# A change to a kernel

A Trainium2 kernel in Tile for eight cores. Each change is traced through the code before it is run; then its result is given, and at the end why.

## The inputs

From the reference program:

~~~python
kernel_name = 'mk_flamingo_gated_d1_seqx_r4_fb8cf6'
~~~

The reference program's inputs, by name, type and shape, before any split over the cores:

~~~text
x: bfloat16 [16, 256, 512]
ctx_2048: bfloat16 [16, 256, 512]
g_xattn: bfloat16 [1]
g_ffn: bfloat16 [1]
L0_xattn_ssm_kernel: bfloat16 [32, 512]
L0_xattn_D: bfloat16 [32]
L0_ffn_conv_w: bfloat16 [512, 2]
L0_ffn_Wq: bfloat16 [512, 256]
L0_ffn_Wk: bfloat16 [512, 256]
L0_ffn_Wv: bfloat16 [512, 512]
L0_ffn_Wg: bfloat16 [512, 512]
L0_ffn_router_w: bfloat16 [16, 32, 2]
L0_ffn_Wout: bfloat16 [512, 512]
~~~

## The kernel

This version passes the check below.

~~~python
import ml_dtypes
import numpy as np
import concourse.bass as bass
import concourse.tile as tile
from concourse import mybir
F32 = mybir.dt.float32
I32 = mybir.dt.int32
BF16 = mybir.dt.bfloat16
F16 = mybir.dt.float16
ACT = mybir.ActivationFunctionType
ALU = mybir.AluOpType
AX = mybir.AxisListType
P = 128
L = 512
NH = 4
NB = 16
EPS = 1e-5
ORDER = (1, 2, 3, 0)
DORDER = (1, 2, 3, 0, 4)
class Buf:
    def __init__(self, tag=None, cap=0, make=None, fifo=False):
        self.tag, self.cap, self.make, self.fifo = tag, cap, make, fifo
        self.tile = None
        self.users = []
    def __getitem__(self, k):
        return self.tile[k]
class Op:
    __slots__ = ("eng", "dur", "fn", "deps", "outs", "bufs", "n", "rank", "ready", "end", "left", "lat", "head")
class Plan:
    def __init__(self):
        self.ops, self.wr, self.rd = [], {}, {}
    def op(self, eng, dur, fn, r=(), w=(), touch=(), after=(), lat=0, head=0):
        o = Op()
        o.eng, o.dur, o.fn, o.n, o.lat, o.head = eng, dur, fn, len(self.ops), lat, head
        deps = set(after)
        for k in r:
            if k in self.wr:
                deps.add(self.wr[k])
        for k in w:
            if k in self.wr:
                deps.add(self.wr[k])
            deps.update(self.rd.get(k, ()))
        for k in r:
            self.rd.setdefault(k, []).append(o)
        for k in w:
            self.wr[k] = o
            self.rd[k] = []
        o.deps = deps
        o.bufs = {k[0] if isinstance(k, tuple) else k for k in (*r, *w, *touch)}
        o.bufs = {b for b in o.bufs if isinstance(b, Buf) and b.tag}
        for b in o.bufs:
            b.users.append(o)
        self.ops.append(o)
        return o
    def run(self, bias, look):
        ops = self.ops
        for o in ops:
            o.outs, o.left, o.ready = [], len(o.deps), 0
        for o in ops:
            for d in o.deps:
                d.outs.append(o)
        def gap(a, b):
            return a.lat + (GAP_SAME.get(a.eng, 0) if a.eng == b.eng else GAP)
        for o in reversed(ops):
            o.rank = o.dur + max([gap(o, q) + q.rank for q in o.outs], default=o.lat)
        prio = {o: o.rank - bias * o.head for o in ops}
        free, slots, alive, left = {}, {}, {}, {}
        for o in ops:
            for b in o.bufs:
                slots.setdefault(b.tag, [0] * b.cap)
                left[b] = len(b.users)
        order_of = {}
        for o in ops:
            for b in sorted(o.bufs, key=id):
                if b.fifo and b not in order_of.setdefault(b.tag, []):
                    order_of[b.tag].append(b)
        ready = {o for o in ops if not o.left}
        out = []
        while ready:
            best = {}
            for o in ready:
                t = max(free.get(o.eng, 0), o.ready)
                ok = True
                for b in o.bufs:
                    if b not in alive:
                        fr = slots[b.tag]
                        if not fr or (b.fifo and order_of[b.tag][0] is not b):
                            ok = False
                            break
                        t = max(t, min(fr) + GAP)
                if ok:
                    best.setdefault(o.eng, []).append((t, o))
            assert best, "no operation can be placed: " + str(len(ready))
            pick = None
            for eng, c in best.items():
                t0 = min(t for t, _ in c)
                t, o = max((e for e in c if e[0] <= t0 + look), key=lambda e: (prio[e[1]], -e[1].n))
                if pick is None or t < pick[0]:
                    pick = (t, o)
            t, o = pick
            ready.remove(o)
            for b in o.bufs:
                if b not in alive:
                    fr = slots[b.tag]
                    fr.remove(min(fr))
                    if b.fifo:
                        order_of[b.tag].pop(0)
                    alive[b] = 0
                left[b] -= 1
                alive[b] = max(alive[b], t + o.dur)
                if not left[b]:
                    slots[b.tag].append(alive[b])
            o.end = t + o.dur
            free[o.eng] = o.end
            out.append(o)
            for q in o.outs:
                q.left -= 1
                q.ready = max(q.ready, o.end + gap(o, q))
                if not q.left:
                    ready.add(q)
        assert len(out) == len(ops)
        return out
PE, AC, DV, PL, DM, IN = "pe", "act", "dve", "pool", "dma", "in"
GAP = 180
GAP_SAME = {DV: 130, AC: 180, PL: 150, PE: 0}
BIAS = 9000
LOOK = 100
POOL_Z2 = (1, 2)
POOL_M1 = (0, 1)
def input_shard_spec():
    core = ("core_a", "core_b", "hbm")
    return {
        "x": (None, core, None),
        "ctx_2048": (None, core, None),
        "L0_xattn_ssm_kernel": (core, None),
        "L0_xattn_D": (core,),
    }
def _consts():
    p = np.arange(P)
    b = p % NB
    j = p // NB
    eye = np.eye(P, dtype=np.float32)
    same = j[:, None] == j[None, :]
    mask = (same & (b[:, None] <= b[None, :])).astype(np.float32)
    mask64 = np.concatenate([mask[:64, :64], mask[64:, 64:]], 0)
    tri = (p[::-1, None] <= p[None, :]).astype(np.float32)
    blk = p[:, None] // 32 == p[None, :] // 32
    cen = eye - blk.astype(np.float32) / 32.0
    sel = (p[:, None] // 32 == np.arange(4)[None, :]).astype(np.float32)
    inv = 1.0 / 10000.0 ** (np.arange(0, 16, 2, dtype=np.float32) / 16.0)
    ang = b[:, None].astype(np.float32) * inv[None, :]
    cos, sin = np.cos(ang), np.sin(ang)
    cc = np.concatenate([cos, cos], 1)
    ss = np.concatenate([-sin, sin], 1)
    lp1 = (b[:, None] + 1).astype(np.float32)
    return np.concatenate([eye, eye, tri, mask, cen, cc, ss, sel, -sel, lp1, eye[::-1], mask64], 1).astype(np.float16)
C_TRI, C_MASK, C_CEN, C_CC, C_SS, C_SEL, C_LP, C_FLIP, C_M64 = 256, 384, 512, 640, 656, 672, 680, 681, 809
def kernel(tc, ins, outs):
    nc = tc.nc
    x, ctx = ins["x"], ins["ctx_2048"]
    out = outs[0]
    cst = _consts()
    NC_ = cst.shape[1]
    ctab = nc.inline_tensor(cst)
    itab = nc.inline_tensor(np.eye(P, dtype=np.float32).astype(ml_dtypes.bfloat16))
    kpad = nc.dram_tensor("kpad", [1, 2 * P], BF16)
    with tc.tile_pool(name="const", bufs=1) as cp, \
            tc.tile_pool(name="work", bufs=2) as wp, \
            tc.tile_pool(name="small", bufs=3) as sp, \
            tc.tile_pool(name="psx", bufs=1, space=bass.MemoryType.PSUM) as px:
        def bank(tag, cap, dt=F32, n=512, fifo=False):
            return Buf("ps_" + tag, cap, lambda: px.tile([P, n], dt, tag=tag, bufs=cap, name=tag), fifo)
        def work(name, shape, dt=F16, cap=2, fifo=False):
            return Buf(name, cap, lambda: wp.tile([P] + shape, dt, tag=name, bufs=cap, name=name), fifo)
        ctx_sb = cp.tile([P, NH, L], BF16, name="ctx_sb")
        x_sb = cp.tile([P, NH, L], BF16, name="x_sb")
        zer = cp.tile([1, P], BF16, name="zer")
        cb = cp.tile([P, NC_], F16, name="cb")
        toep = cp.tile([P, NH, L], F16, name="toep")
        toepr = cp.tile([P, NH, L], BF16, name="toepr")
        dvec = cp.tile([P, NH], BF16, name="dvec")
        gv = cp.tile([P, 2], BF16, name="gv")
        wqk = cp.tile([P, 4, 512], BF16, name="wqk")
        wv = cp.tile([P, 4, 512], BF16, name="wv")
        wg = cp.tile([P, 4, 512], BF16, name="wg")
        wo = cp.tile([P, 4, 512], BF16, name="wo")
        cw = cp.tile([P, 4, 2], BF16, name="cw")
        rwc = cp.tile([P, 4, 2], BF16, name="rwc")
        ka = ins["L0_xattn_ssm_kernel"][:, :]
        kp = kpad[:, :]
        def row_view(t, h, n=1):
            return t[:, 8 * h:8 * h + 8, :].rearrange("b j l -> j b l")
        def load_w(eng, dst, name):
            eng.dma_start(out=dst, in_=ins[name][:, :].rearrange("(t p) n -> p t n", p=P))
        def load_toep(eng, h):
            if h:
                src = bass.AP(ka.tensor, ka.offset + h * L - (P - 1), [[1, P], [1, L]])
                eng.dma_start(out=toepr[:, h, :], in_=src)
            else:
                eng.dma_start(out=toepr[:, h, P:], in_=bass.AP(ka.tensor, ka.offset + 1, [[1, P], [1, L - P]]))
                eng.dma_start(out=toepr[:, h, 0:P], in_=bass.AP(kp.tensor, kp.offset + 1, [[1, P], [1, P]]))
        h0 = ORDER[0]
        identb = cp.tile([P, P], BF16, name="identb")
        nc.scalar.dma_start(out=ctx_sb[:, h0, :], in_=row_view(ctx, h0))
        nc.sync.dma_start(out=identb[:], in_=itab[:, :])
        load_toep(nc.sync, h0)
        nc.scalar.dma_start(out=x_sb[:, h0, :], in_=row_view(x, h0))
        nc.sync.dma_start(out=cb[:], in_=ctab[:, :])
        nc.gpsimd.dma_start(out=dvec[:], in_=ins["L0_xattn_D"][:].partition_broadcast(P))
        nc.gpsimd.dma_start(out=gv[:, 0:1], in_=ins["g_xattn"][:].partition_broadcast(P))
        nc.gpsimd.dma_start(out=gv[:, 1:2], in_=ins["g_ffn"][:].partition_broadcast(P))
        nc.gpsimd.memset(zer[:], 0.0)
        nc.gpsimd.dma_start(out=kp[:, 0:P], in_=zer[:])
        nc.gpsimd.dma_start(out=kp[:, P:2 * P], in_=ka[0:1, 0:P])
        load_w(nc.sync, wv[:], "L0_ffn_Wv")
        h = ORDER[1]
        nc.sync.dma_start(out=ctx_sb[:, h, :], in_=row_view(ctx, h))
        nc.sync.dma_start(out=x_sb[:, h, :], in_=row_view(x, h))
        load_toep(nc.sync, h)
        nc.sync.dma_start(out=rwc[:], in_=ins["L0_ffn_router_w"][:, :, :].rearrange("(t a) d r -> (a d) t r", a=4))
        nc.sync.dma_start(out=cw[:], in_=ins["L0_ffn_conv_w"][:, :].rearrange("(t p) k -> p t k", p=P))
        load_w(nc.sync, wqk[:, :, 0:256], "L0_ffn_Wq")
        load_w(nc.sync, wqk[:, :, 256:512], "L0_ffn_Wk")
        load_w(nc.sync, wg[:], "L0_ffn_Wg")
        for h in ORDER[2:]:
            nc.sync.dma_start(out=ctx_sb[:, h, :], in_=row_view(ctx, h))
            nc.sync.dma_start(out=x_sb[:, h, :], in_=row_view(x, h))
            load_toep(nc.sync, h)
        load_w(nc.sync, wo[:], "L0_ffn_Wout")
        ieye = cb[:, 0:256]
        ident = cb[:, 0:128]
        tri = cb[:, C_TRI:C_TRI + P]
        flip = cb[:, C_FLIP:C_FLIP + P]
        maskb = cb[:, C_MASK:C_MASK + P]
        mask64 = cb[:, C_M64:C_M64 + 64]
        ccb = cb[:, C_CC:C_CC + 16]
        ssb = cb[:, C_SS:C_SS + 16]
        lp1 = cp.tile([P, 1], F32, name="lp1")
        dvf = cp.tile([P, NH], F32, name="dvf")
        tg = cp.tile([P, 2], F32, name="tg")
        mhalf = cp.tile([P, 1], F32, name="mhalf")
        qn = cp.tile([P, 4, NH, L], F16, name="qn")
        cwf = cp.tile([P, 4, 2], F32, name="cwf")
        dg = cp.tile([P, 2, 4, P], F16, name="dg")
        w2 = cp.tile([P, 2, 4, 16], F16, name="w2")
        wvc = cp.tile([P, 4, 512], F16, name="wvc")
        cenb = cp.tile([P, P], BF16, name="cenb")
        rsel = cp.tile([P, 4, 2, 4], BF16, name="rsel")
        wvT = cp.tile([P, 4, 512], BF16, name="wvT")
        xtp = [cp.tile([P, 4, 8, 17], F16, name="xtp%d" % c) for c in range(NH)]
        every = {c: [cp.tile([P, 8, w], BF16, name="every%d_%d" % (c, i)) for i in range(512 // w)]
                 for c in ORDER for w in (256 if c == ORDER[-1] else 512,)}
        plan = Plan()
        V, S, G, T = nc.vector, nc.scalar, nc.gpsimd, nc.tensor
        head = [0]
        def op(eng, dur, fn, r=(), w=(), touch=(), after=(), lat=0):
            def emit(o):
                for b in o.bufs:
                    if b.tile is None:
                        b.tile = b.make()
                fn()
            return plan.op(eng, dur, emit, r, w, touch, after, lat, head[0])
        def arrives(ns, *keys):
            plan.op("in%d" % len(plan.ops), ns, lambda o: None, (), keys)
        for i, (h, tc_, tx, tt) in enumerate(zip(ORDER, (2900, 6700, 11600, 12700), (4000, 7200, 12000, 13200), (3400, 7500, 12400, 13700))):
            arrives(tc_, ("ctx", h))
            arrives(tx, ("x", h))
            arrives(tt, ("toepr", h))
        arrives(2300, "identb")
        arrives(4700, "cb")
        arrives(3900, "dvec")
        arrives(6300, "gv")
        arrives(6200, "wv")
        arrives(7800, "rwc")
        arrives(8000, "cw")
        arrives(9600, "wqk")
        arrives(11200, "wg")
        arrives(15200, "wo")
        op(DV, 70, lambda: V.tensor_copy(dvf[:], dvec[:]), ["dvec"], ["dvf"])
        op(AC, 95, lambda: S.activation(tg[:], gv[:], ACT.Tanh), ["gv"], ["tg"])
        op(PL, 41, lambda: G.memset(mhalf[:], -0.5), [], ["mhalf"])
        op(PL, 124, lambda: G.tensor_copy(lp1[:], cb[:, C_LP:C_LP + 1]), ["cb"], ["lp1"])
        def newton(v, n, y):
            a = work("nwa%d" % n, [n], F32, 3)
            op(DV, 80, lambda: V.tensor_scalar(y[:].bitcast(I32), v[:].bitcast(I32), -0.5, 0x5F3759DF, ALU.mult, ALU.add), [v], [y])
            for _ in range(3):
                op(DV, 80, lambda: V.tensor_tensor(a[:], y[:], y[:], ALU.mult), [y], [a])
                op(DV, 80, lambda: V.scalar_tensor_tensor(a[:], a[:], -0.5, v[:], ALU.mult, ALU.mult), [a, v], [a])
                op(DV, 80, lambda: V.scalar_tensor_tensor(y[:], a[:], 1.5, y[:], ALU.add, ALU.mult), [a, y], [y])
        def ln(src, srckey, i, touch=()):
            s6, mv, v, y = work("s6", [6], F32, 3), work("mv", [2], F32, 4), work("v1", [1], F32, 3), work("r1", [1], F32, 4)
            op(DV, 600, lambda: V.bn_stats(s6[:], src()), [srckey], [s6])
            op(DV, 75, lambda: V.bn_aggr(mv[:], s6[:]), [s6], [mv])
            op(DV, 70, lambda: V.tensor_scalar(v[:], mv[:, 1:2], EPS, None, ALU.add), [mv], [v])
            if i in (0, NH - 1):
                newton(v, 1, y)
            else:
                op(PL, 505, lambda: G.tensor_tensor(y[:], v[:], mhalf[:], ALU.pow), [v, "mhalf"], [y])
            return mv, y
        def toeplitz(i, h):
            t0 = work("t0", [P], F16, 2)
            op(DV, 135, lambda: V.tensor_tensor(t0[:], toepr[:, h, 0:P], tri, ALU.mult), [("toepr", h), "cb"], [t0])
            op(DV, 263, lambda: V.scalar_tensor_tensor(toep[:, h, 0:P], flip, dvf[:, h:h + 1], t0[:], ALU.mult, ALU.add),
               [t0, "dvf", "cb"], [("toep", h, 0)])
            if i:
                op(PL, 443, lambda: G.tensor_copy(toep[:, h, P:L], toepr[:, h, P:L]), [("toepr", h)], [("toep", h, 1)])
            else:
                op(DV, 169, lambda: V.tensor_copy(toep[:, h, P:L], toepr[:, h, P:L]), [("toepr", h)], [("toep", h, 1)])
        def qprep(i, h):
            mv, y = ln(lambda: x_sb[:, h, :], ("x", h), i)
            rs = work("rs", [1], F32, 3)
            op(DV, 130, lambda: V.tensor_scalar(rs[:], y[:], tg[:, 0:1], None, ALU.mult), [y, "tg"], [rs])
            op(DV, 323, lambda: V.tensor_scalar(qn[:, 0, h, :], x_sb[:, h, :], mv[:, 0:1], rs[:], ALU.subtract, ALU.mult),
               [("x", h), mv, rs], [("q", h, 0)])
            for d in range(1, 4):
                if i == 0:
                    rp = bank("m", 4)
                    def f1(d=d, rp=rp):
                        T.matmul(rp[:], ieye[:, 16 * d:16 * d + P], qn[:, 0, h, :], start=True, stop=True)
                    def f2(d=d, rp=rp):
                        S.copy(qn[:, d, h, :], rp[:])
                    op(PE, 263, f1, [("q", h, 0), "cb"], [rp])
                    op(AC, 478, f2, [rp], [("q", h, d)])
                else:
                    def f3(d=d):
                        k = 16 * d
                        nc.sync.dma_start(out=qn[0:P - k, d, h, :], in_=qn[k:P, 0, h, :])
                        nc.sync.dma_start(out=qn[P - k:P, d, h, :], in_=qn[0:k, 0, h, :])
                    op(DM, 1100, f3, [("q", h, 0)], [("q", h, d)], lat=2000)
        xs = {}
        def xattn(i, h):
            cr = work("cr", [L], BF16, 3, True)
            ca = ctx_sb[:, h, :]
            back = bass.AP(ca.tensor, ca.offset + P - 1, [list(ca.ap[0]), [P, 4], [-1, P]])
            eng, o, dur = (G, PL, 550) if i else (V, DV, 202)
            op(o, dur, lambda: eng.tensor_copy(cr[:].rearrange("p (k c) -> p k c", k=4), back), [("ctx", h)], [cr])
            tp = bank("t", 1, BF16, 1024)
            def transp():
                tpv = tp[:, 0:768].rearrange("p (k c) -> p k c", k=4)
                for k in range(4):
                    src = cr[:, P * k:P * k + P]
                    T.transpose(tpv[:, k, 0:128], src, identb[:])
                    T.transpose(tpv[:, k, 128:192], src, identb[:, 0:64])
            op(PE, 400, transp, [cr, "identb"], [tp])
            cT = work("cT", [4, 192], F16, 2, True)
            op(AC, 691, lambda: S.copy(cT[:], tp[:, 0:768].rearrange("p (k c) -> p k c", k=4)), [tp], [cT])
            kv = work("kv", [5, 4, P], F16, 2, True)
            for d in DORDER:
                def f(d=d):
                    V.tensor_tensor(kv[:, d, :, :], cT[:, :, 0:P], cT[:, :, 16 * d:16 * d + P], ALU.mult)
                op(DV, 335, f, [cT], [(kv, d)])
            toeplitz(i, h)
            qprep(i, h)
            acc = bank("acc", 1, fifo=True)
            first = op(PE, 263, lambda: T.matmul(acc[:], identb[:], x_sb[:, h, :], start=True, stop=False),
                       [("x", h), "identb"], [(acc, 0)])
            adds = []
            def reduce(d, z, last=False):
                def f():
                    T.matmul(acc[:], ieye[:, P - 16 * d:2 * P - 16 * d] if d else ident, z[:], start=False, stop=last)
                adds.append(op(PE, 263, f, [z, "cb"], [(acc, 1)] if last else [], [acc], [first] + (adds if last else [])))
            z2s = {}
            for n, d in enumerate(DORDER):
                y = bank("y", 2, fifo=True)
                def conv(d=d, y=y):
                    for k in range(4):
                        T.matmul(y[:, P * k:L], kv[:, d, k, :], toep[:, h, 0:L - P * k], start=(k == 0), stop=(k == 3))
                op(PE, 670, conv, [(kv, d), ("toep", h, 0), ("toep", h, 1)], [y])
                ysb = work("ysb", [L], F16, 4, True)
                def evac(y=y, ysb=ysb):
                    S.copy(ysb[:], y[:])
                op(AC, 478, evac, [y], [ysb])
                z = work("z", [L], F16, 6, True)
                def gate(z=z, ysb=ysb):
                    V.tensor_tensor(z[:], ysb[:], qn[:, 0, h, :], ALU.mult)
                op(DV, 335, gate, [ysb, ("q", h, 0)], [z])
                if d:
                    reduce(d, z, n == 4)
                else:
                    z2s[0] = z
                if 1 <= d <= 3:
                    z2 = z2s[d] = work("z2", [L], F16, 6, True)
                    e, o, dur = (G, PL, 1107) if d in POOL_Z2 else (V, DV, 335)
                    def gate2(z2=z2, ysb=ysb, d=d, e=e):
                        e.tensor_tensor(z2[:], ysb[:], qn[:, d, h, :], ALU.mult)
                    op(o, dur, gate2, [ysb, ("q", h, d)], [z2])
                if d in (2, 0):
                    pair = (1, 2) if d == 2 else (3, 0)
                    a, b = z2s[pair[0]], z2s[pair[1]]
                    def add(a=a, b=b):
                        G.tensor_tensor(a[:], a[:], b[:], ALU.add)
                    op(PL, 1107, add, [a, b], [a])
                    reduce(0, a)
            x1 = work("x1", [L], F16, 4)
            mv, y = ln(lambda: acc[:], (acc, 1), i)
            nb = work("nb", [1], F32, 3)
            op(DV, 70, lambda: V.scalar_tensor_tensor(nb[:], mv[:, 0:1], -1.0, y[:], ALU.mult, ALU.mult), [mv, y], [nb])
            xn = work("xn", [L], F16, 2)
            op(AC, 664, lambda: S.activation(xn[:], acc[:], ACT.Identity, bias=nb[:], scale=y[:]), [(acc, 1), nb, y], [xn])
            op(AC, 478, lambda: S.copy(x1[:], acc[:]), [(acc, 1)], [x1])
            xs[h] = (x1, xn)
        def prep_conv():
            for c in range(NH):
                def f0(c=c):
                    G.memset(xtp[c][:, :, :, 0:1], 0.0)
                op(PL, 141, f0, [], [("xtp0", c)])
            op(PL, 130, lambda: G.tensor_copy(cwf[:], cw[:]), ["cw"], ["cwf"])
            for k in range(2):
                for t in range(4):
                    def f1(k=k, t=t):
                        G.tensor_scalar(dg[:, k, t, :], ident, cwf[:, t, k:k + 1], None, ALU.mult)
                    op(PL, 574, f1, ["cwf", "cb"], [("dg", k, t)])
        def prep_v():
            op(PL, 230, lambda: G.tensor_copy(cenb[:], cb[:, C_CEN:C_CEN + P]), ["cb"], ["cenb"])
            op(PL, 195, lambda: G.tensor_tensor(
                rsel[:], rwc[:].unsqueeze(3).to_broadcast([P, 4, 2, 4]),
                cb[:, C_SEL:C_SEL + 8].rearrange("p (r a) -> p r a", r=2).unsqueeze(1).to_broadcast([P, 4, 2, 4]), ALU.mult),
               ["rwc", "cb"], ["rsel"])
            for u in range(4):
                tp = bank("m", 4, BF16, 512)
                def f1(u=u, tp=tp):
                    for t in range(4):
                        T.transpose(tp[:, P * t:P * t + P], wv[:, t, P * u:P * u + P], identb[:])
                def f2(u=u, tp=tp):
                    S.copy(wvT[:, u, :], tp[:])
                op(PE, 270, f1, ["wv", "identb"], [tp])
                op(AC, 478, f2, [tp], [("wvT", u)])
            w2p = bank("m", 4)
            for t in range(4):
                cps = bank("m", 4)
                def f3(t=t, cps=cps):
                    for u in range(4):
                        lhs = wvT[:, u, P * t:P * t + P]
                        T.matmul(cps[:, P * u:P * u + P], lhs, cenb[:], start=True, stop=True)
                        for r in range(2):
                            T.matmul(w2p[:, 16 * t + 4 * u:16 * t + 4 * u + 4], lhs, rsel[:, u, r, :], start=(r == 0), stop=(r == 1))
                def f4(t=t, cps=cps):
                    S.copy(wvc[:, t, :], cps[:])
                op(PE, 450, f3, [("wvT", u) for u in range(4)] + ["cenb", "rsel"], [cps, (w2p, t)])
                op(AC, 478, f4, [cps], [("wvc", t)])
            w2v = lambda: w2p[:, 0:64].rearrange("p (t a) -> p t a", t=4)
            op(DV, 131, lambda: V.tensor_copy(w2[:, 0], w2v()), [(w2p, t) for t in range(4)], ["w2h"])
            op(DV, 135, lambda: V.tensor_tensor(w2[:, 1], w2v(), w2[:, 0], ALU.subtract), [(w2p, t) for t in range(4)] + ["w2h"], ["w2"])
        def ffn(i, c):
            last = i == NH - 1
            x1, xn = xs[c]
            xp = xtp[c]
            xt = bank("t", 1, F16, 1024)
            def tr():
                for t in range(4):
                    T.transpose(xt[:, P * t:P * t + P], xn[:, P * t:P * t + P], ident)
            op(PE, 270, tr, [xn, "cb"], [xt])
            op(AC, 478, lambda: S.copy(xp[:, :, :, 1:17], xt[:, 0:512].rearrange("p (t j b) -> p t j b", t=4, j=8)), [xt], [("xtp", c)])
            hps = bank("m", 4)
            def cv():
                for t in range(4):
                    sl = slice(P * t, P * t + P)
                    T.matmul(hps[:, sl], dg[:, 1, t, :], xp[:, t, :, 1:17], start=True, stop=False)
                    T.matmul(hps[:, sl], dg[:, 0, t, :], xp[:, t, :, 0:16], start=False, stop=True)
            op(PE, 540, cv, [("xtp", c), ("xtp0", c)] + [("dg", k, t) for k in range(2) for t in range(4)], [hps])
            hT = work("hT", [4, P], F16, 3)
            op(AC, 478, lambda: S.activation(hT[:].rearrange("p t n -> p (t n)"), hps[:], ACT.Silu), [hps], [hT])
            dps = bank("m", 4)
            def rt_():
                for t in range(4):
                    for e in range(2):
                        T.matmul(dps[:, 0:16], hT[:, t, :], w2[:, e, t, :], start=(t == 0 and e == 0), stop=(t == 3 and e == 1))
            op(PE, 200, rt_, [hT, "w2"], [dps])
            def proj(w, key):
                ps = bank("m", 4)
                def f():
                    for t in range(4):
                        T.matmul(ps[:], hT[:, t, :], w[:, t, :], start=(t == 0), stop=(t == 3))
                op(PE, 1060, f, [hT] + key, [ps])
                return ps
            qkps = proj(wqk, ["wqk"])
            sgn = work("sgn", [16], F16, 3)
            op(DV, 85, lambda: V.tensor_scalar(sgn[:], dps[:, 0:16], 0.0, 2.0, ALU.is_ge, ALU.mult), [dps], [sgn])
            op(DV, 85, lambda: V.tensor_scalar(sgn[:], sgn[:], -1.0, None, ALU.add), [sgn], [sgn])
            th = work("th", [16], F32, 3)
            op(AC, 64, lambda: S.activation(th[:], dps[:, 0:16], ACT.Tanh, scale=0.5), [dps], [th])
            op(PE, 30, lambda: T.matmul(dps[:, 32:48], maskb, sgn[:], start=True, stop=True), [sgn, "cb"], [(dps, 1)])
            nsc = work("nsc", [16], F32, 3)
            op(DV, 85, lambda: V.tensor_tensor(nsc[:], dps[:, 32:48], sgn[:], ALU.mult), [(dps, 1), sgn], [nsc])
            qk = work("qk", [512], F16, 2)
            op(AC, 264, lambda: S.activation(qk[:, 0:256], qkps[:, 0:256], ACT.Silu), [qkps], [(qk, 0)])
            op(AC, 264, lambda: S.copy(qk[:, 256:512], qkps[:, 256:512]), [qkps], [(qk, 1)])
            m1, mm2, qk2 = work("m1", [512], F16, 2), work("mm2", [512], F16, 2), work("qk2", [32, 2, 16], F16, 2)
            tq = bank("t", 1, F16, 1024)
            qkT = work("qkT", [2, 4, P], F16, 2)
            for e in range(2):
                def half(t, e=e):
                    return t[:, 256 * e:256 * e + 256].rearrange("p (h f) -> p h f", f=16)
                eng, o, dur = (V, DV, 202) if (last or e not in POOL_M1) else (G, PL, 560)
                q4 = lambda e=e: qk[:, 256 * e:256 * e + 256].rearrange("p (h s f) -> p h s f", s=2, f=8)
                m4 = lambda e=e: mm2[:, 256 * e:256 * e + 256].rearrange("p (h s f) -> p h s f", s=2, f=8)
                def f1(e=e, eng=eng, half=half):
                    eng.tensor_tensor(half(m1), half(qk), ccb.unsqueeze(1).to_broadcast([P, 16, 16]), ALU.mult)
                def f2(e=e, q4=q4, m4=m4):
                    V.tensor_tensor(m4()[:, :, 0, :], q4()[:, :, 1, :], ssb[:, 0:8].unsqueeze(1).to_broadcast([P, 16, 8]), ALU.mult)
                def f3(e=e, q4=q4, m4=m4):
                    V.tensor_tensor(m4()[:, :, 1, :], q4()[:, :, 0, :], ssb[:, 8:16].unsqueeze(1).to_broadcast([P, 16, 8]), ALU.mult)
                def f4(e=e, half=half):
                    V.tensor_tensor(qk2[:, 16 * e:16 * e + 16, 0, :], half(m1), half(mm2), ALU.add)
                def f5(e=e):
                    V.tensor_tensor(qk2[:, 16 * e:16 * e + 16, 1, :], qk2[:, 16 * e:16 * e + 16, 0, :],
                                    sgn[:].unsqueeze(2).to_broadcast([P, 16, 16]), ALU.mult)
                def f6(e=e):
                    qkf = qk2[:].rearrange("p h s f -> p (h s f)")
                    for g in range(4):
                        sl = slice(512 * e + P * g, 512 * e + P * g + P)
                        T.transpose(tq[:, sl], qkf[:, sl], ident)
                def f7(e=e):
                    S.copy(qkT[:, e, :, :].rearrange("p g n -> p (g n)"), tq[:, 512 * e:512 * e + 512])
                op(o, dur, f1, [(qk, e), "cb"], [(m1, e)])
                op(DV, 130, f2, [(qk, e), "cb"], [(mm2, e, 0)])
                op(DV, 130, f3, [(qk, e), "cb"], [(mm2, e, 1)])
                op(DV, 200, f4, [(m1, e), (mm2, e, 0), (mm2, e, 1)], [(qk2, e, 0)])
                op(DV, 335, f5, [(qk2, e, 0), sgn], [(qk2, e, 1)])
                op(PE, 270, f6, [(qk2, e, 0), (qk2, e, 1), "cb"], [(tq, e)])
                op(AC, 478, f7, [(tq, e)], [(qkT, e)])
            gps = proj(wg, ["wg"])
            gsb = work("gsb", [512], F16, 2)
            op(AC, 478, lambda: S.activation(gsb[:], gps[:], ACT.Silu), [gps], [gsb])
            vps = proj(wvc, [("wvc", t) for t in range(4)])
            vsb = work("vsb", [512], F16, 2)
            op(AC, 478, lambda: S.copy(vsb[:], vps[:]), [vps], [vsb])
            ta, ta2, tat, tb, tb2 = [work(n, [16], F32, 3) for n in ("ta", "ta2", "tat", "tb", "tb2")]
            op(PL, 176, lambda: G.tensor_tensor(ta[:], th[:], sgn[:], ALU.mult), [th, sgn], [ta])
            op(PL, 245, lambda: G.tensor_scalar(ta[:], ta[:], 1.0, None, ALU.add), [ta], [ta])
            op(PL, 176, lambda: G.tensor_tensor(ta2[:], ta[:], ta[:], ALU.mult), [ta], [ta2])
            op(PL, 245, lambda: G.tensor_scalar(tat[:], ta[:], tg[:, 1:2], None, ALU.mult), [ta, "tg"], [tat])
            op(PL, 245, lambda: G.tensor_scalar(tb[:], nsc[:], lp1[:], 8.0 * EPS ** 0.5, ALU.add, ALU.mult), [nsc, "lp1"], [tb])
            op(PL, 176, lambda: G.tensor_tensor(tb2[:], tb[:], tb[:], ALU.mult), [tb], [tb2])
            ss = work("ss", [4, 4, 64], BF16, 2)
            ops = bank("m", 4)
            for r in range(4):
                sb = bank("m", 4)
                def f1(r=r, sb=sb):
                    for g in range(4):
                        for a in range(2):
                            sl = slice(64 * a, 64 * a + 64)
                            T.matmul(sb[sl, 64 * g:64 * g + 64], qkT[32 * r:32 * r + 32, 1, g, sl],
                                     qkT[32 * r:32 * r + 32, 0, g, sl], start=True, stop=True)
                def f2(r=r, sb=sb):
                    V.tensor_tensor(ss[:, r, :, :], sb[:, 0:256].rearrange("p (g n) -> p g n", g=4),
                                    mask64.unsqueeze(1).to_broadcast([P, 4, 64]), ALU.mult)
                op(PE, 270, f1, [(qkT, 0), (qkT, 1)], [sb])
                op(DV, 335, f2, [sb, "cb"], [(ss, r)])
            for r in range(4):
                def f3(r=r):
                    for g in range(4):
                        hd = 4 * g + r
                        for a in range(2):
                            sl = slice(64 * a, 64 * a + 64)
                            T.matmul(ops[sl, 32 * hd:32 * hd + 32], ss[sl, r, g, :], vsb[sl, 32 * hd:32 * hd + 32], start=True, stop=True)
                op(PE, 200, f3, [(ss, r), vsb], [(ops, r)])
            allops = [(ops, r) for r in range(4)]
            sq, og = work("sq", [512], F32, 2), work("og", [512], F32, 2)
            op(AC, 478, lambda: S.activation(sq[:], ops[:], ACT.Square), allops, [sq])
            vr, ro = work("vr", [16], F32, 3), work("ro", [16], F32, 3)
            op(DV, 602, lambda: V.tensor_tensor(og[:], ops[:], gsb[:], ALU.mult), allops + [gsb], [og])
            op(DV, 602, lambda: V.tensor_reduce(vr[:], sq[:].rearrange("p (h d) -> p h d", d=32), AX.X, ALU.add), [sq], [vr])
            op(DV, 85, lambda: V.scalar_tensor_tensor(vr[:], vr[:], 1.0 / 32.0, ta2[:], ALU.mult, ALU.mult), [vr, ta2], [vr])
            op(DV, 85, lambda: V.tensor_tensor(vr[:], vr[:], tb2[:], ALU.add), [vr, tb2], [vr])
            newton(vr, 16, ro)
            op(DV, 85, lambda: V.tensor_tensor(ro[:], ro[:], tat[:], ALU.mult), [ro, tat], [ro])
            go, goT = work("go", [512], F16, 2), work("goT", [4, P], F16, 2)
            op(DV, 602, lambda: V.tensor_tensor(go[:].rearrange("p (h d) -> p h d", d=32), og[:].rearrange("p (h d) -> p h d", d=32),
                                                ro[:].unsqueeze(2).to_broadcast([P, 16, 32]), ALU.mult), [og, ro], [go])
            gt = bank("t", 1, F16, 1024)
            def trg():
                for t in range(4):
                    T.transpose(gt[:, P * t:P * t + P], go[:, P * t:P * t + P], ident)
            op(PE, 270, trg, [go, "cb"], [gt])
            op(AC, 478, lambda: S.copy(goT[:].rearrange("p t n -> p (t n)"), gt[:, 0:512]), [gt], [goT])
            fps = bank("m", 4)
            def fin():
                T.matmul(fps[:], ident, x1[:], start=True, stop=False)
                for t in range(4):
                    T.matmul(fps[:], goT[:, t, :], wo[:, t, :], start=False, stop=(t == 3))
            op(PE, 1320, fin, [goT, x1, "wo", "cb"], [fps])
            mine = work("mine", [512], BF16, 2)
            w = 256 if last else 512
            for k in range(512 // w):
                sl = slice(k * w, k * w + w)
                ev = every[c][k]
                def send(k=k, sl=sl, ev=ev):
                    recv = cc.sems[i + k]
                    inc = cc.remote_dma_broadcast_einops(ev[:], mine[:, sl], remote_sem=recv, repeat="R p f -> S p R f")
                    cc.wait_inc(recv, inc, acquire=[ev[:]])
                    for r in range(8):
                        nc.sync.dma_start(out=row_view(out, 4 * r + c)[:, :, sl], in_=ev[:, r, :])
                def cpy(sl=sl):
                    S.copy(mine[:, sl], fps[:, sl])
                op(AC, 478 if w == 512 else 264, cpy, [fps], [(mine, k)])
                op(PL, 250, send, [(mine, k)], [("out", c, k)], lat=9000)
        for i, h in enumerate(ORDER):
            head[0] = i
            xattn(i, h)
            if i == 0:
                prep_conv()
                prep_v()
            ffn(i, h)
        with tc.collective(replica_groups=[list(range(8))], shared_outs=[e[:] for c in ORDER for e in every[c]], sems=NH + 1) as cc:
            ET = mybir.EngineType
            with tc.manual_schedule(engines={ET.PE, ET.Activation, ET.DVE, ET.Pool}):
                for o in plan.run(BIAS, LOOK):
                    o.fn(o)
~~~

## The check

Each version is built for the chip and then run in the instruction-level simulator with its race detector on. The run must end, and the outputs must be finite and agree with the reference within bounds. A version can fail by a data race, a semaphore race, a deadlock, NaN or inf, wrong values, a read of memory that it has not written, or a refusal by the build. The simulator fills memory that was never written with NaN and refuses most reads of bytes that still belong to an earlier tile. Tile gives a tile its slot at its first write; tiles of one tag take their slots in the order in which the code first writes them, while other ready work may be reordered; a deadlock over slots is found when the kernel is built.

## Change 1, to the kernel above

~~~diff
--- before.py
+++ after.py
@@ -589,8 +589,8 @@
                     recv = cc.sems[i + k]
                     inc = cc.remote_dma_broadcast_einops(ev[:], mine[:, sl], remote_sem=recv, repeat="R p f -> S p R f")
                     cc.wait_inc(recv, inc, acquire=[ev[:]])
-                    for r in range(8):
-                        nc.sync.dma_start(out=row_view(out, 4 * r + c)[:, :, sl], in_=ev[:, r, :])
+                    ov = out[:, :, :].rearrange("b (r h j) l -> h j b r l", r=8, j=8)
+                    nc.sync.dma_start(out=ov[c][:, :, :, sl], in_=ev[:])
                 def cpy(sl=sl):
                     S.copy(mine[:, sl], fps[:, sl])
                 op(AC, 478 if w == 512 else 264, cpy, [fps], [(mine, k)])
~~~

### Trace

1. The diff has one hunk, inside `send` in `ffn`. The eight stores `for r in range(8)`, each `row_view(out, 4 * r + c)[:, :, sl]` from `ev[:, r, :]`, become one store on the same SP queue. It goes from `ev[:]` to `ov[c][:, :, :, sl]`, where `ov` is a five-axis view of `out`. The buffers touched are `every[c][k]` (read) and `out` (written). No semaphore, PSUM bank, pool tag or tile shape changes.

2. Do the indices agree? `x` is sharded on its middle axis, and `row_view(x, h)` takes rows 8h..8h+7 for h in 0..3, so a core holds 32 rows. The old store used `4 * r + c` up to 31, so `out` has 256 middle rows. In `"b (r h j) l -> h j b r l"` with r=8 and j=8, h is 256/64 = 4, so `ov[c]` exists for c = 0..3. The new row is 32r + 8c + j. The old row was 8(4r + c) + j, the same number. First trip, c=1, r=0: rows 8..15 both ways. Middle, c=2, r=4: 144..151. Last, c=0, r=7: 224..231. The indices agree.

3. Does the element order agree? The destination order is j, b, r, l with shape [8, 16, 8, w]. The source is [128, 8, w] in order p, r, l. The loads place p = 16j + b through `"b j l -> j b l"`, and `_consts` uses `b = p % NB` with NB = 16. Flattening therefore pairs (j, b) with p, then r with r, then l with l. Totals are 128·8·512 = 524288 elements on each side, or half that per store for w=256. Values would be right if the copy is built.

4. Are the widths right for the last head? ORDER ends in 0, so c=0 has two tiles of w=256; `sl` is 0:256 then 256:512 on the l axis, and `ev[:]` is [128, 8, 256]. The slice is inside 512 both times.

5. Is the read ordered after the arrival? `cc.wait_inc(recv, inc, acquire=[ev[:]])` still comes before the store and acquires all of `ev`, which is what the store reads. Each `every` tile is written by one broadcast and has its own semaphore `cc.sems[i + k]`: 0, 1, 2, then 3 and 4, out of NH + 1 = 5. The store names each destination element once, and different c or `sl` never overlap. No race is opened here.

6. Can the copy be expressed? With strides in elements, the DRAM side is j: step 512, count 8; b: step 256·512 = 131072, count 16; r: step 32·512 = 16384, count 8; l: step 1, count w. Merging j with b would need the j step to be 16·131072; it is 512. Merging b with r would need the b step to be 8·16384 = 131072.

7. That last number needs care: the b step is 131072, which equals 8·16384. So b and r do fuse, into one axis of step 16384 and count 128. The DRAM pattern becomes j (512, 8), br (16384, 128), l (1, w): three axes.

8. Does the fusion survive the source? The source has p: one row, 128; r: step w, 8; l: step 1. The tile row is 8·w elements, so r and l are contiguous in a partition. Partition and r are separate directions, since the Trainium skill says an SBUF DMA takes partitions from dim 0 alone. The pairing must cut DRAM's br axis at r for each partition, and must cut p into j and b. The common iteration is therefore 8 × 16 × 8 × w, four axes, with no pair mergeable on both sides.

9. How does that compare with the old forms? The old store had common axes j, b, l: three. `load_w` has p, t, n: three. The `rwc` load has (a d), t, r: three. The `qn` shifts have two. The new store is the only copy here needing four. Whether the builder's matching of the two patterns takes four axes is not in the printed lines, and the Trainium skill does not say the limit for a plain DMA.

10. Descriptor count: 128·8 = 1024 runs of w·2 bytes. The slowest axis is either 8 or 128, so the least spread is 8 engines at about 128 runs each, far below 65,535. No hang comes from there.

11. Forecast: addresses, order and waits all close, `acquire=[ev[:]]` covering the read. The weak point is the four-axis store into `ov[c][:, :, :, sl]`, one axis beyond every other copy here. A refusal by the build is the likeliest outcome, with the limit itself unseen; if it is accepted, the version passes.

Verdict before the run: the build refuses it (chance of passing: 36 in 100).

### Result

The version passed the check.

## Why change 1 passed

A near version read memory that it had not written, or went out of bounds:

~~~text
concourse.bass_interp.WorkerFailure: Worker process crashed during simulation: 1 (exit code 1), 3 (exit code 1), 6 (exit code 1), 7 (exit code 1), 8 (exit code 1)
Worker 1 raised ValueError: every1_0_167: access pattern [[65536, 8], [512, 128], [1, 512]] at element offset 0, with 2-byte elements, spans bytes [0, 131072) of each partition, counted from the tensor's first byte there, but the tensor's bytes there are [0, 8192). On trn2 a run past the end does not wrap into the next partition: it lands on whatever is allocated after the tensor in the same one. Keep the access inside the tensor, or allocate one tensor that covers the whole range
[cut]
~~~

From that version to this one:

~~~diff
--- before.py
+++ after.py
@@ -591,5 +591,5 @@
                     cc.wait_inc(recv, inc, acquire=[ev[:]])
                     ov = out[:, :, :].rearrange("b (r h j) l -> h j b r l", r=8, j=8)
-                    nc.sync.dma_start(out=ov[c][:, :, :, sl], in_=ev[:].rearrange("(j b) r f -> j b r f", b=16))
+                    nc.sync.dma_start(out=ov[c][:, :, :, sl], in_=ev[:])
                 def cpy(sl=sl):
                     S.copy(mine[:, sl], fps[:, sl])
~~~

The riskiest place is the source operand of the single store. Rule (skill page and message): an SBUF DMA pattern takes its partitions from dim 0 only, and later steps run inside that partition's row. In `in_=ev[:]` dim 0 is the 128 partitions and the later dims are r and f, so for a 512-wide tile a partition spans 8·512·2 = 8192 bytes, exactly the tensor's bytes there.

The near version wrote `ev[:].rearrange("(j b) r f -> j b r f", b=16)`. Its message prints `[[65536, 8], [512, 128], [1, 512]]`. In flat elements j steps 16·4096 = 65536. The b step is 4096 = 8·512, so b and r appear as one axis of 128 steps of 512. Only 8 entries are left in dim 0; the other spans 128·512·2 = 131072 bytes inside a partition, hence the refusal. This version drops that view.

The values agree because `"b (r h j) l -> h j b r l"` puts j and b outermost, so the destination's element order j, b, r, l equals the source's p, r, l with p = 16j + b. The row is 32r + 8c + j, as before. `cc.wait_inc(recv, inc, acquire=[ev[:]])` orders the store's read after the arrival count (declared there; the later read waits). The run shows the build accepted the two operands with different dim counts.

On a chip. No chip run of this version is shown, and a pass in the simulator leaves that open.

The trace in hindsight. Step 8 counts correctly that no neighbouring pair of axes merges on both sides. It went wrong in "The pairing must cut DRAM's br axis at r for each partition": nothing printed says that the build must cut source and destination to one shared list of axes. Step 9 carried this on as a copy "needing four", and step 11 made a refusal out of an axis limit that both steps admitted was not shown. The pass shows no such limit refused this copy. Step 7 had already found the destination to be three axes, j, br and l, and `ev[:]` is three axes as written, with equal totals of 524288 elements and the same order by step 3. That was the printed evidence for acceptance.

Step 8 did cite the partition rule but did not use it for a verdict: applied to `ev[:]`, dim 0 holds all 128 partitions and the rule is kept. The index, width, wait and descriptor counts of steps 2 to 5 and 10 stand. No second fault was named beyond the refusal, which did not occur.

To carry over. When several per-slice SBUF stores are folded into one DMA, check that the SBUF side keeps all its partitions in dim 0 and put the reordering on the DRAM side, then compare element order and totals. Do not infer a refusal from a count over one shared list of axes: where source and destination end in the same last axis, here l of width w, count the axes of each on its own, here three and three.
